# Rebalanced per-tile schedule tables for the Gram batches, one-hot picks and MLP steps of a DLRM tower

A Trainium2 kernel in raw Bass, reviewed for correctness before it was run.

## The reference

~~~python
import numpy as np
import jax
import jax.numpy as jnp
def _softmax(x, axis=-1):
    return jax.nn.softmax(x, axis=axis)
def _gelu(x):
    return jax.nn.gelu(x, approximate=True)
def _silu(x):
    return jax.nn.silu(x)
def _sigmoid(x):
    return jax.nn.sigmoid(x)
def _layernorm(x, axis=-1, eps=1e-05):
    m = jnp.mean(x, axis=axis, keepdims=True)
    v = jnp.var(x, axis=axis, keepdims=True)
    return (x - m) / jnp.sqrt(v + eps)
def _scatter_add(tgt, idx, src, axis=0):
    return tgt.at[idx].add(src)
def _segment_sum(src, seg, n):
    return jax.ops.segment_sum(src, seg, n)
kernel_name = 'mk_dlrm_tower_d1_rec_r8_109305'
def setup_inputs(seed: int=0):
    np.random.seed(seed)
    _w = jnp.asarray
    def _rec_inputs():
        import jax
        import jax.numpy as jnp
        _tk = jax.random.key(seed)
        ids = jnp.stack([jax.random.randint(jax.random.fold_in(_tk, 200 + f), (2048,), 0, v, jnp.int32) for f, v in enumerate([1250, 1250, 12500, 12500, 12500, 12500, 1250, 1250, 1000, 1000, 1000, 125000, 1250, 1000, 1250, 1250, 12500, 12500, 1250, 1000, 12500, 1000, 12500, 1250, 1250, 1250])], axis=1)
        tbl_0 = 0.05 * jax.random.normal(jax.random.fold_in(_tk, 500 + 0), (1250, 128), jnp.float32)
        tbl_1 = 0.05 * jax.random.normal(jax.random.fold_in(_tk, 500 + 1), (1250, 128), jnp.float32)
        tbl_2 = 0.05 * jax.random.normal(jax.random.fold_in(_tk, 500 + 2), (12500, 128), jnp.float32)
        tbl_3 = 0.05 * jax.random.normal(jax.random.fold_in(_tk, 500 + 3), (12500, 128), jnp.float32)
        tbl_4 = 0.05 * jax.random.normal(jax.random.fold_in(_tk, 500 + 4), (12500, 128), jnp.float32)
        tbl_5 = 0.05 * jax.random.normal(jax.random.fold_in(_tk, 500 + 5), (12500, 128), jnp.float32)
        tbl_6 = 0.05 * jax.random.normal(jax.random.fold_in(_tk, 500 + 6), (1250, 128), jnp.float32)
        tbl_7 = 0.05 * jax.random.normal(jax.random.fold_in(_tk, 500 + 7), (1250, 128), jnp.float32)
        tbl_8 = 0.05 * jax.random.normal(jax.random.fold_in(_tk, 500 + 8), (1000, 128), jnp.float32)
        tbl_9 = 0.05 * jax.random.normal(jax.random.fold_in(_tk, 500 + 9), (1000, 128), jnp.float32)
        tbl_10 = 0.05 * jax.random.normal(jax.random.fold_in(_tk, 500 + 10), (1000, 128), jnp.float32)
        tbl_11 = 0.05 * jax.random.normal(jax.random.fold_in(_tk, 500 + 11), (125000, 128), jnp.float32)
        tbl_12 = 0.05 * jax.random.normal(jax.random.fold_in(_tk, 500 + 12), (1250, 128), jnp.float32)
        tbl_13 = 0.05 * jax.random.normal(jax.random.fold_in(_tk, 500 + 13), (1000, 128), jnp.float32)
        tbl_14 = 0.05 * jax.random.normal(jax.random.fold_in(_tk, 500 + 14), (1250, 128), jnp.float32)
        tbl_15 = 0.05 * jax.random.normal(jax.random.fold_in(_tk, 500 + 15), (1250, 128), jnp.float32)
        tbl_16 = 0.05 * jax.random.normal(jax.random.fold_in(_tk, 500 + 16), (12500, 128), jnp.float32)
        tbl_17 = 0.05 * jax.random.normal(jax.random.fold_in(_tk, 500 + 17), (12500, 128), jnp.float32)
        tbl_18 = 0.05 * jax.random.normal(jax.random.fold_in(_tk, 500 + 18), (1250, 128), jnp.float32)
        tbl_19 = 0.05 * jax.random.normal(jax.random.fold_in(_tk, 500 + 19), (1000, 128), jnp.float32)
        tbl_20 = 0.05 * jax.random.normal(jax.random.fold_in(_tk, 500 + 20), (12500, 128), jnp.float32)
        tbl_21 = 0.05 * jax.random.normal(jax.random.fold_in(_tk, 500 + 21), (1000, 128), jnp.float32)
        tbl_22 = 0.05 * jax.random.normal(jax.random.fold_in(_tk, 500 + 22), (12500, 128), jnp.float32)
        tbl_23 = 0.05 * jax.random.normal(jax.random.fold_in(_tk, 500 + 23), (1250, 128), jnp.float32)
        tbl_24 = 0.05 * jax.random.normal(jax.random.fold_in(_tk, 500 + 24), (1250, 128), jnp.float32)
        tbl_25 = 0.05 * jax.random.normal(jax.random.fold_in(_tk, 500 + 25), (1250, 128), jnp.float32)
        _rk = jax.random.fold_in(_tk, 7)
        r_dense_features = -0.000520686 + 1.00062 * jax.random.normal(jax.random.fold_in(_rk, 101), (2048, 128), jnp.float32)
        W_top1 = 0.0405887 * jax.random.normal(jax.random.fold_in(_tk, 801), (607, 512), jnp.float32)
        W_top2 = 0.0441942 * jax.random.normal(jax.random.fold_in(_tk, 802), (512, 256), jnp.float32)
        W_top3 = 0.0625 * jax.random.normal(jax.random.fold_in(_tk, 803), (256, 1), jnp.float32)
        b_top1 = jnp.zeros((512,), jnp.float32)
        b_top2 = jnp.zeros((256,), jnp.float32)
        return (r_dense_features, ids, tbl_0, tbl_1, tbl_2, tbl_3, tbl_4, tbl_5, tbl_6, tbl_7, tbl_8, tbl_9, tbl_10, tbl_11, tbl_12, tbl_13, tbl_14, tbl_15, tbl_16, tbl_17, tbl_18, tbl_19, tbl_20, tbl_21, tbl_22, tbl_23, tbl_24, tbl_25, W_top1, b_top1, W_top2, b_top2, W_top3)
    r_dense_features, ids, tbl_0, tbl_1, tbl_2, tbl_3, tbl_4, tbl_5, tbl_6, tbl_7, tbl_8, tbl_9, tbl_10, tbl_11, tbl_12, tbl_13, tbl_14, tbl_15, tbl_16, tbl_17, tbl_18, tbl_19, tbl_20, tbl_21, tbl_22, tbl_23, tbl_24, tbl_25, W_top1, b_top1, W_top2, b_top2, W_top3 = _rec_inputs()
    def _L0_rec_setup():
        import jax, jax.numpy as jnp
        import numpy as np
        F = 26
        B, D = (2048, 128)
        _IU0, _IU1 = np.triu_indices(F + 1, k=1)
        _IU0 = jnp.asarray(_IU0)
        _IU1 = jnp.asarray(_IU1)
        key = jax.random.key(seed)
        k1, k2 = jax.random.split(key)
        dense_features = jax.random.normal(k1, (B, D), dtype=jnp.float32)
        sparse_features = jax.random.normal(k2, (B, F, D), dtype=jnp.float32)
        return {'dense_features': dense_features, 'sparse_features': sparse_features}
    _L0_rec_all = _L0_rec_setup()
    _L0_rec_in = {k: v for k, v in _L0_rec_all.items() if k in ()}
    del _L0_rec_all
    return {'r_dense_features': r_dense_features, 'ids': ids, 'tbl_0': tbl_0, 'tbl_1': tbl_1, 'tbl_2': tbl_2, 'tbl_3': tbl_3, 'tbl_4': tbl_4, 'tbl_5': tbl_5, 'tbl_6': tbl_6, 'tbl_7': tbl_7, 'tbl_8': tbl_8, 'tbl_9': tbl_9, 'tbl_10': tbl_10, 'tbl_11': tbl_11, 'tbl_12': tbl_12, 'tbl_13': tbl_13, 'tbl_14': tbl_14, 'tbl_15': tbl_15, 'tbl_16': tbl_16, 'tbl_17': tbl_17, 'tbl_18': tbl_18, 'tbl_19': tbl_19, 'tbl_20': tbl_20, 'tbl_21': tbl_21, 'tbl_22': tbl_22, 'tbl_23': tbl_23, 'tbl_24': tbl_24, 'tbl_25': tbl_25, 'W_top1': W_top1, 'b_top1': b_top1, 'W_top2': W_top2, 'b_top2': b_top2, 'W_top3': W_top3}
def reference(r_dense_features, ids, tbl_0, tbl_1, tbl_2, tbl_3, tbl_4, tbl_5, tbl_6, tbl_7, tbl_8, tbl_9, tbl_10, tbl_11, tbl_12, tbl_13, tbl_14, tbl_15, tbl_16, tbl_17, tbl_18, tbl_19, tbl_20, tbl_21, tbl_22, tbl_23, tbl_24, tbl_25, W_top1, b_top1, W_top2, b_top2, W_top3):
    import jax
    import jax.numpy as jnp
    def _L0_rec_ref(dense_features, sparse_features):
        import jax, jax.numpy as jnp
        import numpy as np
        F = 26
        B, D = (2048, 128)
        _IU0, _IU1 = np.triu_indices(F + 1, k=1)
        _IU0 = jnp.asarray(_IU0)
        _IU1 = jnp.asarray(_IU1)
        combined = jnp.concatenate([dense_features[:, None, :], sparse_features], axis=1)
        interactions = jnp.einsum('bfd,bgd->bfg', combined, combined)
        interactions_flat = interactions[:, _IU0, _IU1]
        return jnp.concatenate([dense_features, interactions_flat], axis=1)
    e = jnp.stack([tbl_0[ids[:, 0]], tbl_1[ids[:, 1]], tbl_2[ids[:, 2]], tbl_3[ids[:, 3]], tbl_4[ids[:, 4]], tbl_5[ids[:, 5]], tbl_6[ids[:, 6]], tbl_7[ids[:, 7]], tbl_8[ids[:, 8]], tbl_9[ids[:, 9]], tbl_10[ids[:, 10]], tbl_11[ids[:, 11]], tbl_12[ids[:, 12]], tbl_13[ids[:, 13]], tbl_14[ids[:, 14]], tbl_15[ids[:, 15]], tbl_16[ids[:, 16]], tbl_17[ids[:, 17]], tbl_18[ids[:, 18]], tbl_19[ids[:, 19]], tbl_20[ids[:, 20]], tbl_21[ids[:, 21]], tbl_22[ids[:, 22]], tbl_23[ids[:, 23]], tbl_24[ids[:, 24]], tbl_25[ids[:, 25]]], axis=1)
    z = _L0_rec_ref(r_dense_features, e)
    z = z.reshape(z.shape[0], -1)
    h = jnp.concatenate([z, r_dense_features], axis=1)
    h = jnp.maximum(h @ W_top1 + b_top1, 0.0)
    h = jnp.maximum(h @ W_top2 + b_top2, 0.0)
    y = h @ W_top3
    return y
_drawn_inputs = setup_inputs
def setup_inputs(seed=0):
    import zlib
    import numpy as np
    out = dict(_drawn_inputs(seed))
    spreads = {'b_top1': (0.0, 0.1), 'b_top2': (0.0, 0.1)}
    factors = {}
    for name, (base, spread) in spreads.items():
        noise = np.random.default_rng([zlib.crc32(name.encode()), seed]).standard_normal(out[name].shape)
        drawn = base * np.exp(spread * noise) if base else spread * noise
        out[name] = jnp.asarray(drawn.astype(out[name].dtype))
    for name, factor in factors.items():
        out[name] = (out[name] * factor).astype(out[name].dtype)
    return out
~~~

## The kernel before

This version passed the check below.

~~~python
import numpy as np
import concourse.bass as bass
from concourse import mybir
from contextlib import ExitStack
F32 = mybir.dt.float32
F32R = mybir.dt.float32r
I32 = mybir.dt.int32
ACT = mybir.ActivationFunctionType
ALU = mybir.AluOpType
BATCH, DIM, TABLES = 2048, 128, 26
FEATURES = TABLES + 1
HID1, HID2 = 512, 256
PAIRS = FEATURES * (FEATURES - 1) // 2
P = 128
TILE, CHUNK_TILES, LAP_TILES = P, 2, 4
TILES = BATCH // TILE
CHUNK = TILE * CHUNK_TILES
CHUNKS = BATCH // CHUNK
LAPS = TILES // LAP_TILES
MEMBERS, GROUPS = 4, TILE // 4
CHUNK_GROUPS = GROUPS * CHUNK_TILES
GROUP_COLS = MEMBERS * FEATURES
BATCH_GROUPS = 4
GRAM_BATCHES = GROUPS // BATCH_GROUPS
PART_ROWS = 125
TURNS = [([8, 9], 8), ([10, 13], 8), ([19, 21], 8), ([0], 10)]
PICKED = [f for of_turn, _ in TURNS for f in of_turn]
PARTS_OF = {f: parts for of_turn, parts in TURNS for f in of_turn}
GATHERED = [f for f in range(TABLES) if f not in PICKED]
PLACE = {f: 1 + n for n, f in enumerate(GATHERED + PICKED)}
UNIT = 4
UNITS = [GATHERED[n:n + UNIT] for n in range(0, len(GATHERED), UNIT)]
NU = len(UNITS)
NT = len(TURNS)
MOST = max(len(of_turn) for of_turn, _ in TURNS)
PICK_ITEMS = [(turn, part) for turn, (_, parts) in enumerate(TURNS) for part in range(parts)]
PICKS = len(PICK_ITEMS)
PICK_END = [sum(parts for _, parts in TURNS[:turn + 1]) for turn in range(NT)]
PART_KINDS = sorted(set(PARTS_OF.values()))
RING = 3
PART_AT = {f: sum(PARTS_OF[g] for g in PICKED[:n]) for n, f in enumerate(PICKED)}
ALL_PARTS = sum(PARTS_OF[f] for f in PICKED)
SHIFTS = (FEATURES - 1) // 2
PAIR_TILES = 3
PAIR_F = FEATURES // PAIR_TILES
PAIR_ROWS = SHIFTS * PAIR_F
WRAP_F = FEATURES - SHIFTS
H1_TILES, H2_TILES = HID1 // P, HID2 // P
ACCS = H1_TILES + H2_TILES + 1
LAST_K = [PAIR_TILES] * H1_TILES + [H1_TILES - 1] * H2_TILES + [H2_TILES - 1]
MLP_ITEMS = [(acc, k) for acc in range(ACCS) for k in range(LAST_K[acc] + 1)]
FIRST_CUTS = dict(pick=[0, 7, 14, 21, 28, PICKS])
SECOND_CUTS = dict(gram=[0, 4, 8, 8, 8, GRAM_BATCHES], pick=[0, 4, 11, 18, 26, PICKS])
ODD_CUTS = dict(gram=[0, 1, 2, 4, 6, GRAM_BATCHES], pick=[0, 7, 14, 21, 28, PICKS])
EVEN_CUTS = dict(gram=[0, 3, 6, 8, 8, GRAM_BATCHES], mlp=[0, 4, 8, 12, 19, len(MLP_ITEMS)])
LAST_CUTS = dict(gram=[0, 2, 4, 6, 8, GRAM_BATCHES], mlp=[0, 0, 4, 11, 18, len(MLP_ITEMS)])
def merge(*lists):
    keyed = [((n + 0.5) / len(x), i, v) for i, x in enumerate(lists) for n, v in enumerate(x)]
    return [v for _, _, v in sorted(keyed, key=lambda k: k[:2])]
def events(t, j, u):
    cuts = (FIRST_CUTS if t == 0 else SECOND_CUTS if t == 1 else LAST_CUTS if t == TILES - 1
            else ODD_CUTS if j % 2 else EVEN_CUTS)
    items = dict(gram=range(GRAM_BATCHES), pick=range(PICKS), mlp=MLP_ITEMS)
    return [("unit", u)] + merge(*([(kind, n) for n in items[kind][at[u]:at[u + 1]]] for kind, at in cuts.items()))
def steps(emit, lap, tiles):
    for j in tiles:
        t = LAP_TILES * lap + j if isinstance(lap, int) else None
        for u in range(NU):
            for kind, which in events(t, j, u):
                if kind != "mlp" or t != 2:
                    emit(kind, which, lap, j)
def gram_tile(lap, j):
    return (lap, j - 1) if j else (lap - 1, LAP_TILES - 1)
def mlp_chunk(lap, j):
    return 2 * lap + (j + 1) // 2 - 2
def pick_chunk(lap, j):
    return 2 * lap + (j + 1) // 2, (j + 1) // 2 % 2
def build(nc, ids, picked_ids, x_t, tables, w_pairs, w_dense_a, w_dense_b, b1, w2, b2, w3, eye, row_of, out):
    ids_t = ids.rearrange("(t p) f -> t p f", p=P)
    picked_ids_c = picked_ids.rearrange("n (c m) -> c n m", m=CHUNK)
    x_tiles = x_t.rearrange("d (t p) -> t d p", p=TILE)
    x_chunks = x_t.rearrange("d (c n) -> c d n", n=CHUNK)
    out_v = out.rearrange("(c j s q) o -> c o s j q", j=CHUNK_TILES, s=MEMBERS, q=GROUPS)
    scratch = nc.dram_tensor("gram_scratch", [2, FEATURES + SHIFTS, FEATURES, MEMBERS, CHUNK_GROUPS], F32).ap()
    with ExitStack() as ctx:
        def sb(name, shape, dt=F32):
            return ctx.enter_context(nc.sbuf_tensor(name, shape, dt))
        def pb(name):
            return ctx.enter_context(nc.psum_tensor(name, [P, 512], F32))
        def sem(name):
            return ctx.enter_context(nc.semaphore(name))
        index = sb("index", [P, LAP_TILES, TABLES], I32)
        rows = sb("rows", [P, 2, len(GATHERED), DIM])
        x_tile = sb("x_tile", [P, 2, TILE])
        emb = sb("emb", [P, LAP_TILES, GROUPS, MEMBERS, FEATURES])
        halves = sb("halves", [PART_ROWS, 2, ALL_PARTS * DIM], F32R)
        row_sb = sb("row_sb", [PART_ROWS, len(PART_KINDS), max(PART_KINDS)])
        picked_ids_sb = sb("picked_ids_sb", [PART_ROWS, len(PICKED), CHUNK], I32)
        one_hot = sb("one_hot", [PART_ROWS, RING, MOST * CHUNK], F32R)
        gram = sb("gram", [GROUP_COLS, GROUP_COLS, CHUNK_GROUPS])
        pairs = sb("pairs", [PAIR_ROWS, PAIR_TILES, MEMBERS, CHUNK_GROUPS])
        x_mlp = sb("x_mlp", [P, CHUNK])
        pair_halves = sb("pair_halves", [PAIR_ROWS, 2, PAIR_TILES, CHUNK], F32R)
        wp_halves = sb("wp_halves", [PAIR_ROWS, 2, PAIR_TILES, HID1], F32R)
        wx_sb = sb("wx_sb", [P, HID1])
        w2_sb = sb("w2_sb", [P, H1_TILES, HID2])
        w3_sb = sb("w3_sb", [P, H2_TILES])
        b1_sb = sb("b1_sb", [P, H1_TILES])
        b2_sb = sb("b2_sb", [P, H2_TILES])
        eye_sb = sb("eye_sb", [P, P])
        h1 = sb("h1", [P, H1_TILES, CHUNK])
        h2 = sb("h2", [P, H2_TILES, CHUNK])
        y_row = h2[0:1, 0, :]
        spare = emb[:, 1:4].rearrange("p j q s f -> p (j q s f)")
        raw_tables = [spare[0:PART_ROWS, PART_AT[f] * DIM:(PART_AT[f] + PARTS_OF[f]) * DIM] for f in PICKED]
        wxb_sb = spare[:, ALL_PARTS * DIM:ALL_PARTS * DIM + HID1]
        wp_at = ALL_PARTS * DIM + HID1
        wp_sb = spare[0:PAIR_ROWS, wp_at:wp_at + PAIR_TILES * HID1].rearrange("r (k n) -> r k n", k=PAIR_TILES)
        unit_ps = [pb(f"unit_ps{i}") for i in range(2)]
        gram_ps = [pb(f"gram_ps{i}") for i in range(2)]
        mlp_ps = [pb(f"mlp_ps{i}") for i in range(2)]
        turn_ps = [pb(f"turn_ps{i}") for i in range(2)]
        index_in = [sem(f"index_in{i}") for i in range(LAP_TILES)]
        x_in = [sem(f"x_in{i}") for i in range(2)]
        picked_in = [sem(f"picked_in{i}") for i in range(NT)]
        gathered = [[sem(f"gathered{i}_{u}") for u in range(NU)] for i in range(2)]
        table_in = [sem(f"table_in{n}") for n in range(len(PICKED))]
        high_split, low_split = sem("high_split"), sem("low_split")
        weights_in, row_in, eye_in = sem("weights_in"), sem("row_in"), sem("eye_in")
        dense_summed = sem("dense_summed")
        x_placed = sem("x_placed")
        unit_ready, unit_taken = sem("unit_ready"), sem("unit_taken")
        one_hot_ready, one_hot_used, turn_taken = sem("one_hot_ready"), sem("one_hot_used"), sem("turn_taken")
        gram_ready, gram_taken = sem("gram_ready"), sem("gram_taken")
        scratch_out = sem("scratch_out")
        x_mlp_in, pairs_in = sem("x_mlp_in"), [sem(f"pairs_in{k}") for k in range(PAIR_TILES)]
        wp_split, pairs_high_split, pairs_split = sem("wp_split"), sem("pairs_high_split"), sem("pairs_split")
        mlp_ready = sem("mlp_ready")
        h1_taken, h2_taken, y_taken, y_out = sem("h1_taken"), sem("h2_taken"), sem("y_taken"), sem("y_out")
        gram_left = sem("gram_left")
        units_opened, loads_opened = sem("units_opened"), sem("loads_opened")
        WEIGHT_DMAS, SCRATCH_DMAS = 7, 2 * MEMBERS
        def emb_place(j, place, n):
            return emb[:, j, :, :, place:place + n].rearrange("d q s f -> d f s q")
        def number(lap, j):
            return LAP_TILES * lap + j
        def table_half(half, n):
            at = PART_AT[PICKED[n]] * DIM
            return halves[:, half, at:at + PARTS_OF[PICKED[n]] * DIM]
        def early(lap, j, tiles):
            return isinstance(lap, int) and number(lap, j) < tiles
        block = ctx.enter_context(nc.Block())
        @block.sync
        def _(sp):
            def load_index(lap, j):
                t = number(lap, j)
                if not early(lap, j, LAP_TILES):
                    sp.wait_ge(unit_ready, NU * (t - LAP_TILES + 1))
                    sp.sem_inc(loads_opened, 1)
                sp.dma_start(index[:, j, :], ids_t[t]).then_inc(index_in[j], 16)
            def load_x(lap, j):
                t = number(lap, j)
                if not early(lap, j, 2):
                    sp.wait_ge(x_placed, t - 1)
                    sp.sem_inc(loads_opened, 1)
                sp.dma_start(x_tile[:, j % 2, :], x_tiles[t]).then_inc(x_in[j % 2], 16)
            def load_picked_ids(c):
                if not (isinstance(c, int) and c == 0):
                    sp.wait_ge(one_hot_ready, PICKS * c)
                    sp.sem_inc(loads_opened, 1)
                for turn, (of_turn, _) in enumerate(TURNS):
                    n0 = PICKED.index(of_turn[0])
                    n1 = n0 + len(of_turn)
                    sp.dma_start(picked_ids_sb[:, n0:n1, :], picked_ids_c[c][n0:n1].unsqueeze(0).broadcast_to(
                        [PART_ROWS, n1 - n0, CHUNK])).then_inc(picked_in[turn], 16)
            def bounce(c, i):
                sp.wait_ge(gram_taken, GRAM_BATCHES * CHUNK_TILES * (c + 1))
                sp.sem_inc(loads_opened, 1)
                for s in range(MEMBERS):
                    r = FEATURES * s
                    own = gram[r:r + FEATURES, r:r + FEATURES, :]
                    wrapped = gram[r:r + SHIFTS, r + WRAP_F:r + FEATURES, :]
                    sp.dma_start(scratch[i, 0:FEATURES, :, s, :], own).then_inc(scratch_out, 16)
                    sp.dma_start(scratch[i, FEATURES:FEATURES + SHIFTS, WRAP_F:, s, :],
                                 wrapped).then_inc(scratch_out, 16)
                sp.wait_ge(h1_taken, H1_TILES * c + 1)
                sp.sem_inc(loads_opened, 1)
                sp.dma_start(x_mlp[:, :], x_chunks[c]).then_inc(x_mlp_in, 16)
                sp.wait_ge(scratch_out, 16 * SCRATCH_DMAS * (c + 1))
                sp.sem_inc(gram_left, 1)
                row = FEATURES * MEMBERS * CHUNK_GROUPS
                for k in range(PAIR_TILES):
                    first = scratch[i, 1 + PAIR_F * k, PAIR_F * k, 0, :]
                    src = bass.AP(tensor=first.tensor, offset=first.offset,
                                  ap=[[row, SHIFTS], [row + MEMBERS * CHUNK_GROUPS, PAIR_F],
                                      [1, MEMBERS * CHUNK_GROUPS]])
                    sp.dma_start(pairs[:, k].rearrange("r s g -> r (s g)"), src).then_inc(pairs_in[k], 16)
                for k in range(PAIR_TILES):
                    sp.wait_ge(pairs_in[k], 16 * (c + 1))
                sp.sem_inc(loads_opened, 1)
            load_index(0, 0)
            load_x(0, 0)
            load_picked_ids(0)
            for n, f in enumerate(PICKED):
                sp.dma_start(raw_tables[n], tables[f].rearrange("(p r) d -> p (r d)", r=PARTS_OF[f])
                             ).then_inc(table_in[n], 16)
                if n == 0:
                    sp.dma_start(eye_sb[:, :], eye).then_inc(eye_in, 16)
                    load_index(0, 1)
                    load_x(0, 1)
            load_index(0, 2)
            load_index(0, 3)
            load_picked_ids(1)
            load_x(0, 2)
            load_x(0, 3)
            with sp.Fori(1, LAPS) as lap:
                load_index(lap, 0)
                load_index(lap, 1)
                load_picked_ids(2 * lap)
                bounce(2 * lap - 2, 0)
                load_x(lap, 0)
                load_x(lap, 1)
                load_index(lap, 2)
                load_index(lap, 3)
                load_picked_ids(2 * lap + 1)
                bounce(2 * lap - 1, 1)
                load_x(lap, 2)
                load_x(lap, 3)
            bounce(CHUNKS - 2, 0)
            bounce(CHUNKS - 1, 1)
        @block.gpsimd
        def _(pool):
            def gather_tile(lap, j):
                i = j % 2
                pool.wait_ge(index_in[j], 16 * (lap + 1))
                pool.sem_inc(units_opened, 1)
                for u, unit in enumerate(UNITS):
                    if not early(lap, j, 2):
                        pool.wait_ge(unit_ready, NU * (number(lap, j) - 2) + u + 1)
                        pool.sem_inc(units_opened, 1)
                    for f in unit:
                        nc.gpsimd.indirect_dma_start(
                            out=rows[:, i, PLACE[f] - 1, :], out_offset=None, in_=tables[f],
                            in_offset=bass.IndirectOffsetOnAxis(ap=index[:, j, f:f + 1], axis=0),
                        ).then_inc(gathered[i][u], 16)
            for j in range(LAP_TILES):
                gather_tile(0, j)
            with pool.Fori(1, LAPS) as lap:
                for j in range(LAP_TILES):
                    gather_tile(lap, j)
        def mlp_operands(acc, k):
            if acc < H1_TILES:
                m = slice(acc * P, (acc + 1) * P)
                if k == 0:
                    return [(wx_sb[:, m], x_mlp[:, :].rearrange("d (j s q) -> d s j q", j=CHUNK_TILES, s=MEMBERS))]
                w_high, w_low = wp_halves[:, 0, k - 1, m], wp_halves[:, 1, k - 1, m]
                high, low = pair_halves[:, 0, k - 1, :], pair_halves[:, 1, k - 1, :]
                return [(w_high, high), (w_high, low), (w_low, high)]
            if acc < H1_TILES + H2_TILES:
                m = acc - H1_TILES
                return [(w2_sb[:, k, m * P:(m + 1) * P], h1[:, k, :])]
            return [(w3_sb[:, k:k + 1], h2[:, k, :])]
        @block.tensor
        def _(pe):
            def unit(lap, j, u):
                i, n = j % 2, NU * number(lap, j) + u
                pe.wait_ge(gathered[i][u], 16 * len(UNITS[u]) * (2 * lap + j // 2 + 1))
                if not (isinstance(lap, int) and n < 2):
                    pe.wait_ge(unit_taken, n - 1)
                for a, f in enumerate(UNITS[u]):
                    last = nc.tensor.transpose(unit_ps[(j + u) % 2][:, a * TILE:(a + 1) * TILE],
                                               rows[:, i, PLACE[f] - 1, :], eye_sb[:, :])
                last.then_inc(unit_ready, 1)
            def gram_batch(lap, j, b):
                if b == 0:
                    pe.wait_ge(unit_taken, NU * (number(lap, j) + 1))
                    pe.wait_ge(x_placed, number(lap, j) + 1)
                    pe.wait_ge(turn_taken, NT * (2 * lap + j // 2 + 1))
                n = GRAM_BATCHES * number(lap, j) + b
                if not (isinstance(lap, int) and n < 2):
                    pe.wait_ge(gram_taken, n - 1)
                for a in range(BATCH_GROUPS):
                    q = b * BATCH_GROUPS + a
                    group = emb[:, j, q, :, :].rearrange("d s f -> d (s f)")
                    last = nc.tensor.matmul(gram_ps[b % 2][0:GROUP_COLS, a * GROUP_COLS:(a + 1) * GROUP_COLS],
                                            group, group, start=True, stop=True)
                last.then_inc(gram_ready, 1)
            def pick(c, n):
                turn, part = PICK_ITEMS[n]
                of_turn, parts = TURNS[turn]
                if part == 0:
                    if isinstance(c, int) and c == 0:
                        pe.wait_ge(low_split, PICKED.index(of_turn[-1]) + 1)
                    if not (isinstance(c, int) and NT * c + turn < 2):
                        pe.wait_ge(turn_taken, NT * c + turn - 1)
                pe.wait_ge(one_hot_ready, PICKS * c + n + 1)
                for a, f in enumerate(of_turn):
                    at = (PART_AT[f] + part) * DIM
                    for half in range(2):
                        last = nc.tensor.matmul(
                            turn_ps[turn % 2][:, a * CHUNK:(a + 1) * CHUNK], halves[:, half, at:at + DIM],
                            one_hot[:, n % RING, a * CHUNK:(a + 1) * CHUNK],
                            start=(part == 0 and a == 0 and half == 0),
                            stop=(part == parts - 1 and a == len(of_turn) - 1 and half == 1),
                            skip_group_check=True)
                last.then_inc(one_hot_used, 1)
            def mlp_item(c, acc, k):
                if acc == 0 and k == 0:
                    pe.wait_ge(x_mlp_in, 16 * (c + 1))
                    pe.wait_ge(y_taken, c + 1)
                if acc == 0 and k > 0:
                    pe.wait_ge(pairs_split, PAIR_TILES * c + k)
                if acc == 1 and k == 0:
                    pe.wait_ge(h2_taken, H2_TILES * c + 1)
                if 2 <= acc < H1_TILES and k == 0:
                    pe.wait_ge(h1_taken, H1_TILES * c + acc)
                if acc == H1_TILES and k == 0:
                    pe.wait_ge(h1_taken, H1_TILES * (c + 1) + 1)
                if acc == ACCS - 1 and k == 0:
                    pe.wait_ge(h2_taken, H2_TILES * (c + 1) + 1)
                o = mlp_ps[acc % 2][0:(1 if acc == ACCS - 1 else P), 0:CHUNK]
                products = mlp_operands(acc, k)
                for n, (lhs, rhs) in enumerate(products):
                    last = nc.tensor.matmul(o, lhs, rhs, start=(k == 0 and n == 0),
                                            stop=(k == LAST_K[acc] and n == len(products) - 1))
                if k == LAST_K[acc]:
                    last.then_inc(mlp_ready, 1)
            def emit(kind, which, lap, j):
                if kind == "unit":
                    unit(lap, j, which)
                elif kind == "gram":
                    gram_batch(*gram_tile(lap, j), which)
                elif kind == "pick":
                    pick(pick_chunk(lap, j)[0], which)
                else:
                    mlp_item(mlp_chunk(lap, j), *which)
            pe.sem_inc(gram_ready, 1)
            pe.wait_ge(eye_in, 16)
            steps(emit, 0, range(3))
            pe.wait_ge(weights_in, 16 * WEIGHT_DMAS)
            pe.wait_ge(dense_summed, 1)
            pe.wait_ge(wp_split, 2)
            with pe.Fori(1, LAPS) as lap:
                steps(emit, lap - 1, [3])
                steps(emit, lap, range(3))
            steps(emit, LAPS - 1, [3])
            for b in range(GRAM_BATCHES):
                gram_batch(LAPS - 1, LAP_TILES - 1, b)
            for acc, k in MLP_ITEMS:
                mlp_item(CHUNKS - 1, acc, k)
        @block.scalar
        def _(act):
            for started, n in ((h1_taken, 1), (h2_taken, 1), (y_taken, 1), (y_out, 16)):
                act.sem_inc(started, n)
            act.dma_start(row_sb[:], row_of).then_inc(row_in, 16)
            def place_x(lap, j):
                t = number(lap, j)
                if not early(lap, j, 3):
                    act.wait_ge(gram_ready, GRAM_BATCHES * (t - 3) + 1)
                act.wait_ge(x_in[j % 2], 16 * (2 * lap + j // 2 + 1))
                nc.scalar.copy(emb_place(j, 0, 1)[:, 0],
                               x_tile[:, j % 2, :].rearrange("d (s q) -> d s q", s=MEMBERS)).then_inc(x_placed, 1)
            def take_unit(lap, j, u):
                act.wait_ge(unit_ready, NU * number(lap, j) + u + 1)
                n = len(UNITS[u])
                src = unit_ps[(j + u) % 2][:, 0:n * TILE].rearrange("d (f s q) -> d f s q", f=n, s=MEMBERS)
                nc.scalar.copy(emb_place(j, PLACE[UNITS[u][0]], n), src).then_inc(unit_taken, 1)
            def take_batch(lap, j, b):
                if b == 0 and j % 2 == 0 and not early(lap, j, 2):
                    act.wait_ge(gram_left, 2 * lap + j // 2)
                act.wait_ge(gram_ready, GRAM_BATCHES * number(lap, j) + b + 2)
                g0 = (j % 2) * GROUPS + b * BATCH_GROUPS
                src = gram_ps[b % 2][0:GROUP_COLS, 0:BATCH_GROUPS * GROUP_COLS].rearrange(
                    "r (q n) -> r n q", q=BATCH_GROUPS)
                nc.scalar.copy(gram[:, :, g0:g0 + BATCH_GROUPS], src).then_inc(gram_taken, 1)
            def take_turn(c, i, turn):
                of_turn, _ = TURNS[turn]
                act.wait_ge(one_hot_used, PICKS * c + PICK_END[turn])
                if isinstance(c, int) and c == 0 and turn == 0:
                    act.wait_ge(low_split, len(PICKED))
                if isinstance(c, int) and c == 1 and turn == 0:
                    act.wait_ge(dense_summed, 1)
                    act.wait_ge(wp_split, 2)
                if not (isinstance(c, int) and c < 2):
                    act.wait_ge(gram_ready, GRAM_BATCHES * CHUNK_TILES * (c - 1) + 1)
                for a in range(CHUNK_TILES):
                    src = turn_ps[turn % 2][:, 0:len(of_turn) * CHUNK].rearrange(
                        "d (f j s q) -> d f j s q", f=len(of_turn), j=CHUNK_TILES, s=MEMBERS)[:, :, a]
                    last = nc.scalar.copy(emb_place(CHUNK_TILES * i + a, PLACE[of_turn[0]], len(of_turn)), src)
                last.then_inc(turn_taken, 1)
            def take_acc(c, acc):
                act.wait_ge(mlp_ready, ACCS * c + acc + 1)
                if acc < H1_TILES:
                    nc.scalar.activation(h1[:, acc, :], mlp_ps[acc % 2][:, 0:CHUNK], ACT.Relu,
                                         bias=b1_sb[:, acc:acc + 1]).then_inc(h1_taken, 1)
                elif acc < ACCS - 1:
                    m = acc - H1_TILES
                    if m == 0:
                        act.wait_ge(y_out, 16 * (c + 1))
                    nc.scalar.activation(h2[:, m, :], mlp_ps[acc % 2][:, 0:CHUNK], ACT.Relu,
                                         bias=b2_sb[:, m:m + 1]).then_inc(h2_taken, 1)
                else:
                    nc.scalar.copy(y_row, mlp_ps[acc % 2][0:1, 0:CHUNK]).then_inc(y_taken, 1)
                    act.wait_ge(y_taken, c + 2)
                    act.dma_start(out_v[c], y_row.rearrange("o (s j q) -> o s j q", s=MEMBERS,
                                                                  j=CHUNK_TILES)).then_inc(y_out, 16)
            def emit(kind, which, lap, j):
                if kind == "unit":
                    if which == 0:
                        place_x(lap, j)
                    take_unit(lap, j, which)
                elif kind == "gram":
                    take_batch(*gram_tile(lap, j), which)
                elif kind == "pick" and which + 1 in PICK_END:
                    take_turn(*pick_chunk(lap, j), PICK_END.index(which + 1))
                elif kind == "mlp" and which[1] == LAST_K[which[0]]:
                    take_acc(mlp_chunk(lap, j), which[0])
            for n in range(len(PICKED)):
                act.wait_ge(table_in[n], 16)
                nc.scalar.copy(table_half(0, n), raw_tables[n]).then_inc(high_split, 1)
            for dst, src in ((wp_sb, w_pairs), (wx_sb[:], w_dense_a), (wxb_sb, w_dense_b), (w2_sb[:], w2),
                             (w3_sb[:], w3), (b1_sb[:], b1), (b2_sb[:], b2)):
                act.dma_start(dst, src).then_inc(weights_in, 16)
            steps(emit, 0, range(3))
            act.wait_ge(weights_in, 16 * WEIGHT_DMAS)
            with act.Fori(1, LAPS) as lap:
                steps(emit, lap - 1, [3])
                steps(emit, lap, range(3))
            steps(emit, LAPS - 1, [3])
            for b in range(GRAM_BATCHES):
                take_batch(LAPS - 1, LAP_TILES - 1, b)
            for acc in range(ACCS):
                take_acc(CHUNKS - 1, acc)
            act.wait_ge(y_out, 16 * (CHUNKS + 1))
        @block.vector
        def _(dve):
            def build_one_hots(c, picks=range(PICKS)):
                for n in picks:
                    turn, part = PICK_ITEMS[n]
                    of_turn, parts = TURNS[turn]
                    if part == 0:
                        dve.wait_ge(picked_in[turn], 16 * (c + 1))
                    if n >= RING:
                        dve.wait_ge(one_hot_used, PICKS * c + n + 1 - RING)
                    elif not (isinstance(c, int) and c == 0):
                        dve.wait_ge(one_hot_used, PICKS * (c - 1) + max(range(n, PICKS, RING)) + 1)
                    n0 = PICKED.index(of_turn[0])
                    n1 = n0 + len(of_turn)
                    kind = PART_KINDS.index(parts)
                    nc.vector.tensor_scalar(
                        one_hot[:, n % RING, 0:(n1 - n0) * CHUNK],
                        picked_ids_sb[:, n0:n1, :].rearrange("p a m -> p (a m)"),
                        row_sb[:, kind, part:part + 1], None, ALU.is_equal).then_inc(one_hot_ready, 1)
            def split_tables(start, end):
                for n in range(start, end):
                    dve.wait_ge(high_split, n + 1)
                    nc.vector.tensor_tensor(table_half(1, n), raw_tables[n], table_half(0, n).bitcast(F32),
                                            ALU.subtract).then_inc(low_split, 1)
            def split_pairs(c):
                dve.wait_ge(h1_taken, H1_TILES * c + 1)
                for k in range(PAIR_TILES):
                    whole = pairs[:, k].rearrange("r s g -> r (s g)")
                    dve.wait_ge(pairs_in[k], 16 * (c + 1))
                    nc.vector.tensor_copy(pair_halves[:, 0, k, :], whole).then_inc(pairs_high_split, 1)
                    dve.wait_ge(pairs_high_split, PAIR_TILES * c + k + 1)
                    nc.vector.tensor_tensor(pair_halves[:, 1, k, :], whole, pair_halves[:, 0, k, :].bitcast(F32),
                                            ALU.subtract).then_inc(pairs_split, 1)
            dve.wait_ge(row_in, 16)
            build_one_hots(0, range(RING))
            split_tables(0, 2)
            build_one_hots(0, range(RING, PICK_END[0]))
            split_tables(2, 4)
            build_one_hots(0, range(PICK_END[0], PICK_END[1]))
            split_tables(4, len(PICKED))
            build_one_hots(0, range(PICK_END[1], PICKS))
            dve.wait_ge(weights_in, 16 * WEIGHT_DMAS)
            nc.vector.tensor_tensor(wx_sb[:, :], wx_sb[:, :], wxb_sb, ALU.add).then_inc(dense_summed, 1)
            nc.vector.tensor_copy(wp_halves[:, 0], wp_sb).then_inc(wp_split, 1)
            dve.wait_ge(wp_split, 1)
            nc.vector.tensor_tensor(wp_halves[:, 1], wp_sb, wp_halves[:, 0].bitcast(F32),
                                    ALU.subtract).then_inc(wp_split, 1)
            build_one_hots(1)
            with dve.Fori(2, CHUNKS) as c:
                build_one_hots(c)
                split_pairs(c - 2)
            split_pairs(CHUNKS - 2)
            split_pairs(CHUNKS - 1)
def pair_rows():
    feature_at = [0] + [1 + f for f in GATHERED + PICKED]
    index = {}
    for i in range(FEATURES):
        for j in range(i + 1, FEATURES):
            index[i, j] = len(index)
    found = np.zeros((PAIR_ROWS, PAIR_TILES), np.int64)
    for k in range(PAIR_TILES):
        for d in range(SHIFTS):
            for n in range(PAIR_F):
                f = PAIR_F * k + n
                a, b = feature_at[f], feature_at[(f + d + 1) % FEATURES]
                found[d * PAIR_F + n, k] = index[min(a, b), max(a, b)]
    return found
def kernel(**inputs):
    import concourse.bacc as bacc
    from concourse.bass_utils import run_bass_kernel_spmd
    a = {k: np.ascontiguousarray(v) for k, v in inputs.items()}
    w1 = a["W_top1"]
    row_of = np.zeros((PART_ROWS, len(PART_KINDS), max(PART_KINDS)), np.float32)
    for kind, parts in enumerate(PART_KINDS):
        row_of[:, kind, :parts] = np.arange(PART_ROWS * parts).reshape(PART_ROWS, parts)
    arrays = {
        "ids": a["ids"],
        "picked_ids": np.ascontiguousarray(a["ids"][:, PICKED].T),
        "x_t": np.ascontiguousarray(a["r_dense_features"].T),
        "w_pairs": np.ascontiguousarray(w1[DIM:DIM + PAIRS][pair_rows()]),
        "w_dense_a": np.ascontiguousarray(w1[:DIM]),
        "w_dense_b": np.ascontiguousarray(w1[DIM + PAIRS:]),
        "b1": np.ascontiguousarray(a["b_top1"].reshape(H1_TILES, P).T),
        "w2": np.ascontiguousarray(a["W_top2"].reshape(H1_TILES, P, HID2).transpose(1, 0, 2)),
        "b2": np.ascontiguousarray(a["b_top2"].reshape(H2_TILES, P).T),
        "w3": np.ascontiguousarray(a["W_top3"].reshape(H2_TILES, P).T),
        "eye": np.eye(P, dtype=np.float32),
        "row_of": row_of,
    }
    for f in range(TABLES):
        arrays[f"tbl_{f}"] = a[f"tbl_{f}"]
    nc = bacc.Bacc("TRN2", target_bir_lowering=False, num_devices=1)
    ap = {k: nc.dram_tensor(k, v.shape, mybir.dt.from_np(v.dtype), kind="ExternalInput").ap()
          for k, v in arrays.items()}
    out = nc.dram_tensor("y", (BATCH, 1), F32, kind="ExternalOutput").ap()
    build(nc, ap["ids"], ap["picked_ids"], ap["x_t"], [ap[f"tbl_{f}"] for f in range(TABLES)], ap["w_pairs"], ap["w_dense_a"],
          ap["w_dense_b"], ap["b1"], ap["w2"], ap["b2"], ap["w3"], ap["eye"], ap["row_of"], out)
    r = run_bass_kernel_spmd(nc, [arrays], core_ids=[0])
    return r.results[0]["y"]
~~~

## The change

The kernel interleaves transposes, Gram matmuls, one-hot table picks and the MLP of an earlier chunk, using cut tables that say which items follow each of a tile's five units. This version moves the Gram batches of odd tiles later, spreads the Gram and MLP items of even tiles evenly, and starts the last tile's Gram and MLP work one unit later. TensorE and ScalarE both walk the same tables, so their streams stay in step. The aim is to give gathers, scratch bounces and pair loads more time before TensorE needs their data.

~~~diff
--- before.py
+++ after.py
@@ -50,11 +50,11 @@
 LAST_K = [PAIR_TILES] * H1_TILES + [H1_TILES - 1] * H2_TILES + [H2_TILES - 1]
 MLP_ITEMS = [(acc, k) for acc in range(ACCS) for k in range(LAST_K[acc] + 1)]
 FIRST_CUTS = dict(pick=[0, 7, 14, 21, 28, PICKS])
 SECOND_CUTS = dict(gram=[0, 4, 8, 8, 8, GRAM_BATCHES], pick=[0, 4, 11, 18, 26, PICKS])
-ODD_CUTS = dict(gram=[0, 1, 2, 4, 6, GRAM_BATCHES], pick=[0, 7, 14, 21, 28, PICKS])
-EVEN_CUTS = dict(gram=[0, 3, 6, 8, 8, GRAM_BATCHES], mlp=[0, 4, 8, 12, 19, len(MLP_ITEMS)])
-LAST_CUTS = dict(gram=[0, 2, 4, 6, 8, GRAM_BATCHES], mlp=[0, 0, 4, 11, 18, len(MLP_ITEMS)])
+ODD_CUTS = dict(gram=[0, 0, 0, 2, 5, 8], pick=[0, 6, 13, 20, 27, PICKS])
+EVEN_CUTS = dict(gram=[0, 1, 3, 4, 6, 8], mlp=[0, 5, 10, 15, 20, 26])
+LAST_CUTS = dict(gram=[0, 0, 2, 4, 6, 8], mlp=[0, 0, 0, 4, 11, 18])
 def merge(*lists):
     keyed = [((n + 0.5) / len(x), i, v) for i, x in enumerate(lists) for n, v in enumerate(x)]
     return [v for _, _, v in sorted(keyed, key=lambda k: k[:2])]
 def events(t, j, u):
~~~

## The check

The check is the build for the chip, then a run in the instruction-level simulator with its race detector on. The run must end, and the outputs must be finite and agree with the reference within bounds. The ways it can end:

A. it passes
B. a data race: two accesses to the same memory (SBUF, PSUM or DRAM) that nothing orders, a PSUM bank conflict among them
C. a semaphore race: a wait that different increments can meet, or an increment or clear that is not ordered with a wait and can change what the wait sees
D. deadlock or hang: instructions wait on each other for ever, whether the build finds the cycle, the simulator stops, or the run times out
E. NaN or inf turns up in an output or on the way
F. wrong values: finite, but they differ from the reference by more than the check allows
G. a read of memory that was never written or still holds another tile's data, or an access out of bounds
H. the build refuses the kernel: no space, an operand or instruction that the hardware rules do not allow, or a check of the builder such as low-precision accumulation
I. the chip stops the program with an error

## The review, before the run

The diff touches only cut tables, so two questions matter. Does each table still emit every item once, and do the waits still hold in the new order?

**Constants.** `GRAM_BATCHES` is 8, `PICKS` is 8+8+8+10 = 34, and `NU` is 5 (19 gathered tables in units of 4). `MLP_ITEMS` holds 4·4 + 2·4 + 2 = 26 items. `events` emits `items[kind][at[u]:at[u + 1]]` for u = 0..4, so a table covers its list only if its sixth entry reaches the list's length.

**Coverage.**
- `ODD_CUTS`: gram ends at 8 and pick at `PICKS`, so both are complete. Empty slices are harmless in `merge`.
- `EVEN_CUTS`: gram ends at 8 and mlp at 26, so both are complete. Tile 2 skips its MLP through `t != 2`.
- `LAST_CUTS`: gram ends at 8, which is complete. `mlp=[0, 0, 0, 4, 11, 18]` ends at 18, so items 18 to 25 are never emitted. The old row ended at `len(MLP_ITEMS)`.

**What is lost.** Tile 15 is emitted by `steps(emit, LAPS - 1, [3])`, with `mlp_chunk(3, 3)` = 6. Items 0–15 are accumulators 0–3, 16–19 are acc 4, 20–23 are acc 5, and 24–25 are acc 6. Chunk 6 therefore stops after acc 4, k = 1. The tail loops run only `CHUNKS - 1` = 7, and no other line finishes chunk 6.

**Counts afterwards.**
- `mlp_ready`: chunks 0–5 give 42 and chunk 6 gives 4, for a total of 46.
- `y_taken`: 1 initial increment plus 6 gives 7.
- `h1_taken`: 1 + 28 = 29, so `bounce(7)` and `split_pairs(7)` on `h1_taken >= 29` still pass. `x_mlp_in` reaches 128.
- TensorE finishes tile 15's Gram batches and enters `mlp_item(7, 0, 0)`. There `pe.wait_ge(y_taken, c + 1)` needs 8 and sees 7.
- ScalarE enters `take_acc(7, 0)`. There `act.wait_ge(mlp_ready, ACCS * c + acc + 1)` needs 50 and sees 46.
- Apart from the initial increment, only ScalarE's acc 6 step raises `y_taken`, and only TensorE raises `mlp_ready`. Each engine waits on the other for ever.

**Earlier failures considered.**
- `gram_ps`: the `gram_taken` ≥ n−1 and `gram_ready` waits are indexed by batch number, so moving batches keeps the order. Eight batches per tile keep the `b % 2` parity.
- `emb` reuse: `place_x` waits for the Gram of tile t−4, and `take_turn` waits for `GRAM_BATCHES * CHUNK_TILES * (c - 1) + 1`. Both are satisfied by Gram items of earlier tiles, because every tile still emits all eight.
- `gram` in SBUF: the b = 0 copy of an even tile waits on `gram_left`. That needs h1 of chunk c−2, which runs entirely in tile 2c, before the copy in tile 2c+1. No cycle arises there.
- `pairs` and `pair_halves`: MLP of chunk c−2 at tile 2c needs `pairs_split`. VectorE reaches it after the picks of chunk c, which belong to tile 2c−1.
- `mlp_ps`: acc 0 and acc 1 wait on `y_taken` and `h2_taken` for the previous chunk's user of the bank. `EVEN_CUTS` may cut inside an accumulator, which is safe because that bank's open group is not disturbed.
- `one_hot` ring and `turn_ps`: waits go by pick and turn number, so the new pick cuts do not affect them.
- Shapes, operands, dtypes and numerics are unchanged from a version that passed.
- The abandoned acc 4 group of chunk 6 is never read, because both engines stop first. Its missing outputs never reach a comparison.

**Least trusted place:** the last entry of the `LAST_CUTS` mlp row. It looks like the old row shifted right by one, with its closing 26 pushed out.

Chances: A 1%, B 1%, C 0.5%, D 96%, E 0.2%, F 0.6%, G 0.3%, H 0.3%, I 0.1%.

Forecast: D

## The result

The version deadlocked.

~~~text
DeadlockException: Deadlock detected!
simulate(): machine quiescent with 44 timeline(s) still parked — deadlock:
  core 0 I-2667: parked on DeviceAcquire { device: Engine { engine: PE, component: WAIT_STAGE }, role: OTHER, parts: DeviceParts { mask: 65535, mode: 0 } }
  core 0 I-2667: parked on SemWait { wait: SyncWait { sync_type: semaphore, id: 152, ant_name: Some("y_taken"), wait_mode: sem_ge_imm, wait_value: Some(8), wait_reg: None }, receive_overhead_ns: 29 }
  core 0 I-2669: parked on DeviceAcquire { device: Engine { engine: PE, component: WAIT_STAGE }, role: OTHER, parts: DeviceParts { mask: 65535, mode: 0 } }
  core 0 I-2670: parked on DeviceAcquire { device: Engine { engine: PE, component: WAIT_STAGE }, role: OTHER, parts: DeviceParts { mask: 65535, mode: 0 } }
  core 0 I-2671: parked on DeviceAcquire { device: Engine { engine: PE, component: WAIT_STAGE }, role: OTHER, parts: DeviceParts { mask: 65535, mode: 0 } }
  core 0 I-2673: parked on DeviceAcquire { device: Engine { engine: PE, component: WAIT_STAGE }, role: OTHER, parts: DeviceParts { mask: 65535, mode: 0 } }
  core 0 I-2674: parked on DeviceAcquire { device: Engine { engine: PE, component: WAIT_STAGE }, role: OTHER, parts: DeviceParts { mask: 65535, mode: 0 } }
  core 0 I-2675: parked on DeviceAcquire { device: Engine { engine: PE, component: WAIT_STAGE }, role: OTHER, parts: DeviceParts { mask: 65535, mode: 0 } }
  core 0 I-2677: parked on DeviceAcquire { device: Engine { engine: PE, component: WAIT_STAGE }, role: OTHER, parts: DeviceParts { mask: 65535, mode: 0 } }
  core 0 I-2686: parked on DeviceAcquire { device: Engine { engine: PE, component: ISSUE_QUEUE }, role: OTHER, parts: DeviceParts { mask: 65535, mode: 0 } }
  core 0 I-3343: parked on SemWait
~~~

## The repair

A later version passed the same check. Against the failing version:

~~~diff
--- before.py
+++ after.py
@@ -51,9 +51,9 @@
 MLP_ITEMS = [(acc, k) for acc in range(ACCS) for k in range(LAST_K[acc] + 1)]
 FIRST_CUTS = dict(pick=[0, 7, 14, 21, 28, PICKS])
 SECOND_CUTS = dict(gram=[0, 4, 8, 8, 8, GRAM_BATCHES], pick=[0, 4, 11, 18, 26, PICKS])
-ODD_CUTS = dict(gram=[0, 0, 0, 2, 5, 8], pick=[0, 6, 13, 20, 27, PICKS])
-EVEN_CUTS = dict(gram=[0, 1, 3, 4, 6, 8], mlp=[0, 5, 10, 15, 20, 26])
-LAST_CUTS = dict(gram=[0, 0, 2, 4, 6, 8], mlp=[0, 0, 0, 4, 11, 18])
+ODD_CUTS = dict(gram=[0, 0, 1, 3, 5, 8], pick=[0, 6, 13, 20, 27, PICKS])
+EVEN_CUTS = dict(gram=[0, 2, 4, 6, 7, 8], mlp=[0, 4, 8, 13, 19, 26])
+LAST_CUTS = dict(gram=[0, 2, 4, 5, 7, 8], mlp=[0, 0, 4, 11, 18, 26])
 def merge(*lists):
     keyed = [((n + 0.5) / len(x), i, v) for i, x in enumerate(lists) for n, v in enumerate(x)]
     return [v for _, _, v in sorted(keyed, key=lambda k: k[:2])]
~~~

## Why

**The fault.** It is the last entry of the new `LAST_CUTS` row, `mlp=[0, 0, 0, 4, 11, 18]`. `events` emits `items[kind][at[u]:at[u + 1]]` for five units, so a row covers its list only if its sixth entry reaches the list's length. `MLP_ITEMS` has 16 + 8 + 2 = 26 items. Items 18 to 25 of the chunk on this tile are never emitted. The old row ended in `len(MLP_ITEMS)`.

**Which chunk is cut short.** `LAST_CUTS` serves tile 15, emitted by `steps(emit, LAPS - 1, [3])`, where `mlp_chunk` gives 2·3 + 2 − 2 = 6. Items 0–15 are accumulators 0–3. Items 16 and 17 are accumulator 4 at k = 0 and 1. Accumulator 4 never reaches its last k, and accumulators 5 and 6 never begin. TensorE and ScalarE both walk this table, so both streams omit the same steps.

**The waiter and the missing increment, in code order.**
1. The one `y_taken` increment of chunk 6 belongs in tile 15's events on ScalarE, in `take_acc` for accumulator 6. It is never emitted.
2. TensorE next runs the tail Gram batches of tile 15, then `mlp_item(CHUNKS - 1, acc, k)`. At accumulator 0, k = 0 it executes `pe.wait_ge(y_taken, c + 1)` with c = 7, which needs 8.
3. `y_taken` holds 1 from the start plus 6 from chunks 0–5, so it stays at 7. The tool prints `y_taken` with `wait_value: Some(8)`. In a TensorE wait on `y_taken`, 8 can arise only from c = 7, because the chunks inside the loop go no higher than 5.
4. By the code, ScalarE's tail reaches `take_acc(7, 0)`, which needs `mlp_ready` of 7·7 + 1 = 50. TensorE has signalled 6·7 + 4 = 46.

TensorE waits for ScalarE's `y_taken`. ScalarE can raise it again only after accumulator 6 of chunk 7, which TensorE has not started.

**The repair.** The line that removes the fault is `LAST_CUTS`, whose mlp row becomes `[0, 0, 4, 11, 18, 26]`. It ends at 26 again and has the same values as the version before the change. Chunk 6 then issues all 26 items, `mlp_ready` reaches 49 and `y_taken` reaches 8 before the tail. This is a cure: the dropped work, including the output store of chunk 6, is emitted again.

The new `ODD_CUTS` and `EVEN_CUTS` rows, and the gram part of `LAST_CUTS`, only move items between units. The failing rows for these already ended at 8, `PICKS` and 26. TensorE also walked them through tile 15 before it parked. A smaller repair, not run, changes only the final 18 to 26 and leaves every other entry.

**Not settled.** The log shows part of 44 parked timelines. It names `y_taken` for I-2667 and ends at I-3343 without a semaphore, so ScalarE's place is derived from the code. The repair changes several rows at once, so no run isolates the single entry.

## On a chip

A chip would hang as well, because `y_taken` would stay at 7 while TensorE waits for 8, and the only remaining instruction that raises it, ScalarE's accumulator 6 step of chunk 7, needs matmuls that TensorE issues after that wait. The Trainium skill page "Debugging Trainium Hangs" lists an unsatisfiable set of semaphore waits as a cause of kernel hangs, and the counts come from the code. No chip run is shown.

## The review in hindsight

The review forecast D and named the cause. The deciding step was its coverage check: it took the slice `items[kind][at[u]:at[u + 1]]`, required the sixth entry to reach the list's length, and tested each changed row with the constants worked out. Only the `LAST_CUTS` mlp row failed, with 18 against 26.

It then carried the loss forward instead of stopping at missing outputs. It found the tile's chunk (6), counted `y_taken` at 7 and `mlp_ready` at 46, and set these against the tail's 8 and 50. The tool confirms the wait for 8. The `mlp_ready` side is not visible in the printed log, but it follows from the code. Its checks of the other buffers also hold on recounting, and no real flaw stands out.

## What to carry to other kernels

When a schedule is held in hand-written cut points, check that each row starts at 0, never decreases and ends at the exact length of its list. Writing the last entry as `len(...)` ties it to that list. If items are dropped, follow the semaphores they raise into the next block of code: two engines that read one table omit the same steps together, so their streams agree with each other while the counts expected later no longer do. Rows used only for the last tile deserve their own count, because the loop trips before them can all pass.
